# A change to a kernel

A Trainium2 kernel in raw Bass. Each change is traced through the code before it is run; then its result is given, and at the end why.

## The inputs

From the reference program:

~~~python
kernel_name = 'mk_xattn_ffn_d1_seqx_r8_81d914'
~~~

The reference program's inputs, by name, type and shape:

~~~text
x: float32 [8, 56, 128]
ctx_1024: float32 [8, 1500, 128]
mask_BxS_ik0: int32 [8, 56]
L0_xattn_Wq: float32 [128, 1024]
L0_xattn_Wkv: float32 [128, 2048]
L0_xattn_Wout: float32 [1024, 128]
L0_xattn_bout: float32 [128]
L0_ffn_w1: float32 [8, 128, 512]
L0_ffn_b1: float32 [8, 512]
L0_ffn_w2: float32 [8, 512, 128]
L0_ffn_b2: float32 [8, 128]
~~~

## The kernel

This version passes the check below. Parts that the changes do not touch are left out, as marked.

~~~python
from contextlib import ExitStack
import concourse.bass as bass
from concourse import mybir
F32 = mybir.dt.float32
F32R = mybir.dt.float32r
I32 = mybir.dt.int32
ALU = mybir.AluOpType
ACT = mybir.ActivationFunctionType
AX = mybir.AxisListType
HEADS = 16
DIM_HEAD = 64
SCALE = DIM_HEAD ** -0.5
MASK_NEG = 1000000.0
LN_EPS = 1e-5
GELU_CUBIC = 0.044715
GELU_SLOPE = 2.0 * (2.0 / 3.141592653589793) ** 0.5
P = 128
class Batch:
    def __init__(self, i, off):
        self.i, self.off, self.parity = i, off, off % 2
    def at(self, c, k):
        if self.i is None:
            return c * self.off + k
        return self.i * (2 * c) + (c * self.off + k)
    def later(self, n):
        return Batch(self.i, self.off + n)
class Tally:
    def __init__(self, per_round, rounds):
        self.per_round, self.rounds, self.n, self.i, self.start = per_round, rounds, 0, None, 0
    def enter(self, i):
        self.i, self.start = i, self.n
    def leave(self):
        assert self.n - self.start == self.per_round, (self.n - self.start, self.per_round)
        self.i, self.n = None, self.start + self.per_round * self.rounds
    def value(self, n=None):
        n = self.n if n is None else n
        return n if self.i is None else self.i * self.per_round + n
    def add(self):
        self.n += 1
        return self.value()
def wait(eng, sem, value):
    if not isinstance(value, int) or value > 0:
        eng.wait_ge(sem, value)
def xattn_ffn(nc, x_pairs, ctx, ctx_t, mask_q, wq_t, wk_t, wv_t, w_out, b_out, w1, b1_t, w2, b2, out):
    B, N, D = out.shape
    M = ctx.shape[1]
    E, _, FF = w1.shape
    TM = 12
    MT = M // TM
    Q = HEADS * N
    QT = Q // P
    CH = Q // 2
    KM = 3
    MC = M // KM
    PAIRS = B // 2
    ROUNDS = PAIRS - 1
    FT = FF // P
    HP = HEADS // 2
    TOK = 64
    RING = 3
    assert D == P and MT * TM == M and QT * P == Q and MC * KM == M and E == B and TM % RING == 0
    REFINE_AT, ATT_N_AT, CTX_HI_AT, Z_AT = (4, 1), (4, 2), (3, 2), (7, 1)
    CTXT_HI_AT = [(0, 1), (1, 1), (2, 1)]
    MAX_AT = [
# ... lines 65 to 69 left out
    QK_AT = [(0, 2), (1, 0), (1, 1), (1, 2)]
    SUM_AT, Y_AT, ZT_AT, HID_AT, OUT_AT = (3, 0), (5, 1), (8, 0), (8, 2), (11, 2)
    SUM_DRAINED = (3, 2)
    FOLD_AT = [(3, 0), (3, 1), (3, 2), (4, 0)]
    XNT_AT = (4, 1)
    SHIFT_AT = (0, 1)
    SEEDED = TM - 2
    assert all(len(m) == QT * KM and SHIFT_AT < m[0] for m in MAX_AT) and QK_AT[-1] < MAX_AT[1][0]
    FIRST_JOBS = 2 + 2 * QT * KM + 2 + 4
    ROUND_JOBS = 2 * (QT * KM + 2 + 2) + 4 + 4
    with ExitStack() as stack:
        def sb(name, shape, dt=F32):
            return stack.enter_context(nc.sbuf_tensor(name, shape, dt))
        def sem(name):
            return stack.enter_context(nc.semaphore(name))
# ... lines 85 to 101 left out
        att = sb("att", [P, Q])
        log_sum = sb("log_sum", [P, Q])
        inv_sum = sb("inv_sum", [P, Q])
        att_n = sb("att_n", [P, HEADS, P])
# ... lines 106 to 108 left out
        w_vo = sb("w_vo", [P, HEADS, P])
# ... lines 110 to 112 left out
        b2_sb = sb("b2_sb", [P, PAIRS, D])
        bout_sb = sb("bout_sb", [P, D])
        x_tok = sb("x_tok", [P, PAIRS, D])
        xn_tok = sb("xn_tok", [P, PAIRS, D])
        xn_t = sb("xn_t", [P, PAIRS, P])
        stats = sb("stats", [P, PAIRS, 6])
        meanvar = sb("meanvar", [P, PAIRS, 2])
        veps = sb("veps", [P, PAIRS])
        logv = sb("logv", [P, PAIRS])
        rstd0 = sb("rstd0", [P, PAIRS])
        corr = sb("corr", [P, PAIRS])
        rstd = sb("rstd", [P, PAIRS])
        mask_sb = sb("mask_sb", [P, B * QT], I32)
        negpen = sb("negpen", [P, B * QT])
        x1 = sb("x1", [P, D])
        x2 = sb("x2", [P, D])
        z = sb("z", [P, D])
        z_t = sb("z_t", [P, P])
        hid = sb("hid", [P, 2 * FT, TOK])
        hid_u = sb("hid_u", [P, 2 * FT, TOK])
        hid_e = sb("hid_e", [P, 2 * FT, TOK])
        out_sb = sb("out_sb", [P, D])
        ident = sb("ident", [P, P])
# ... lines 136 to 138 left out
        ps_s = stack.enter_context(nc.psum_tensor("ps_s", [P, 2, 2, 512], F32))
        ps_a = stack.enter_context(nc.psum_tensor("ps_a", [P, 2, 512], F32))
        ps_x = stack.enter_context(nc.psum_tensor("ps_x", [P, 2, 512], F32))
        x_in, wvo_in, small_in = sem("x_in"), sem("wvo_in"), sem("small_in")
        wqk_in = [sem("wqk_in_first_half"), sem("wqk_in_second_half")]
        ctxt_in, ctx_in, ffn_in, out_stored = sem("ctxt_in"), sem("ctx_in"), sem("ffn_in"), sem("out_stored")
# ... lines 145 to 153 left out
        job_ready, job_free = sem("job_ready"), sem("job_free")
        inv_ready, att_n_ready = sem("inv_ready"), sem("att_n_ready")
        var_ready, rstd_ready, z_ready = sem("var_ready"), sem("rstd_ready"), sem("z_ready")
        gelu_in_ready, gelu_exp_ready, gelu_ready = sem("gelu_in_ready"), sem("gelu_exp_ready"), sem("gelu_ready")
        gelu_capped, sigmoid_ready = sem("gelu_capped"), sem("sigmoid_ready")
        vec_step, act_step = sem("vec_step"), sem("act_step")
        block = stack.enter_context(nc.Block())
        def half(t):
            return t.rearrange("p (c q) -> p c q", c=2)
        def folded_heads(w, n):
            return w[:, :, :].rearrange("p (j r) d -> p r j d", r=2)[:, n % 2, 4 * (n // 2):4 * (n // 2) + 4, :]
        def queries_of(bank):
            return bank[:, 0:8 * N].rearrange("p (k e n) -> p k e n", k=4, e=2)
        def tokens_of(pair):
            return pair.pick(xn_t).rearrange("p (e n) -> p e n", e=2)[:, :, 0:N]
        def qk_columns(j):
            return qk[:, :, j * 4 * N:(j + 1) * 4 * N].rearrange("p e (k n) -> p k e n", n=N)
        def new_jobs():
            return Tally(ROUND_JOBS, ROUNDS)
        @block.sync
        def _(sp):
# ... lines 175 to 178 left out
            def load_batch(b):
                n = b.at(1, 0)
                wait(sp, ctxt_lo_ready, b.at(KM, 0))
                sp.dma_start(ctxt_raw[:, :], ctx_t[bass.ds(n, 1), :, :].rearrange("a d m -> d (a m)")).then_inc(ctxt_in, 16)
                wait(sp, ctx_lo_ready, b.at(KM, 0))
                sp.dma_start(ctx_raw[0:MT, :, :], ctx[bass.ds(n, 1), :, :].rearrange("a (t p) d -> p (a t) d", t=TM)).then_inc(ctx_in, 16)
            def load_experts(i):
                sp.dma_start(w1_sb[:, :, :], w1[bass.ds(i * 2, 2), :, :].rearrange("e d f -> d e f")).then_inc(ffn_in, 16)
                for e in range(2):
                    sp.dma_start(w2_sb[:, e, :, :], w2[bass.ds(i * 2 + e, 1), :, :].rearrange("a (t p) d -> p (a t) d", p=P)).then_inc(ffn_in, 16)
            def store_pair(i, drained):
                sp.wait_ge(job_free, drained)
                for e in range(2):
                    sp.dma_start(out[bass.ds(i * 2 + e, 1), :, :].rearrange("a n d -> (a n) d"),
                                 out_sb[TOK * e:TOK * e + N, :]).then_inc(out_stored, 16)
                sp.wait_ge(out_stored, 32 * i + 32)
            load_batch(Batch(None, 0))
            sp.dma_start(mask_sb[:, :], mask_q).then_inc(small_in, 16)
            sp.dma_start(b1_sb[:, :], b1_t).then_inc(small_in, 16)
            sp.dma_start(b2_sb[:, :, :], b2).then_inc(small_in, 16)
            sp.dma_start(bout_sb[:, :], b_out).then_inc(small_in, 16)
            sp.dma_start(wvo_raw[:, 0], wv_t).then_inc(wvo_in, 16)
# ... lines 201 to 209 left out
            load_batch(Batch(None, B - 1))
            store_pair(ROUNDS - 1, FIRST_JOBS + ROUNDS * ROUND_JOBS)
            load_experts(ROUNDS)
            store_pair(ROUNDS, FIRST_JOBS + ROUNDS * ROUND_JOBS + 2 + 2 + 2 + 4)
        @block.tensor
        def _(pe):
            jobs = new_jobs()
            def job():
                wait(pe, job_free, jobs.value(jobs.n - 1))
                bank = jobs.n % 2
                jobs.add()
                return ps_x[:, bank, :]
# ... lines 222 to 270 left out
            def probs_ctx(b, t, between=None):
                u = b.parity
                pe.wait_ge(ex_lo_ready, b.at(TM, t + 1))
                if t == 0:
                    pe.wait_ge(ctx_lo_ready, b.at(KM, KM))
                    wait(pe, att_ready, b.at(1, 0))
                terms = [(ctx_hi, ex_hi), (ctx_hi, ex_lo), (ctx_lo, ex_hi)]
                for n, (a, e) in enumerate(terms):
                    if n == 2 and between is not None:
                        between()
                    for c in range(2):
                        mm = nc.tensor.matmul(ps_a[:, c, 0:CH], a[0:MT, u, t, :], e[0:MT, t % RING, c * CH:(c + 1) * CH],
                                              start=(t == 0 and n == 0), stop=(t == TM - 1 and n == 2))
                mm.then_inc(pv_done, 1)
# ... lines 285 to 289 left out
            def sum_jobs(b):
                pe.wait_ge(ex_summed, b.at(TM - 1, TM - 1))
                for c in range(2):
                    nc.tensor.matmul(job()[:, 0:CH], ones[0:MT, :], ex_sum[0:MT, b.parity, c * CH:(c + 1) * CH],
                                     start=True, stop=True).then_inc(job_ready, 1)
            def y_job(pair):
                bank = job()
                pe.wait_ge(att_n_ready, pair.at_pair(1, 2) + 1)
                for h in range(HEADS):
                    mm = nc.tensor.matmul(bank[:, 0:D], att_n[:, h, :], w_vo[:, h, :], start=(h == 0), stop=(h == HEADS - 1))
                mm.then_inc(job_ready, 1)
            zt_drained = [None]
            def zt_job(pair):
                bank = job()
                pe.wait_ge(z_ready, pair.at_pair(1))
                nc.tensor.transpose(bank[:, 0:P], z[:, :], ident[:, :]).then_inc(job_ready, 1)
                zt_drained[0] = jobs.value()
            def hidden_job(pair):
                bank = job()
                pe.wait_ge(job_free, zt_drained[0])
                pe.wait_ge(ffn_in, pair.at_pair(1, 48))
                for e in range(2):
                    for f in range(FT):
                        g = e * FT + f
                        mm = nc.tensor.matmul(bank[:, g * TOK:(g + 1) * TOK], w1_sb[:, e, f * P:(f + 1) * P],
                                              z_t[:, e * TOK:(e + 1) * TOK], start=True, stop=True)
                mm.then_inc(job_ready, 1)
            def out_job(pair):
                bank = job()
                pe.wait_ge(gelu_ready, pair.at_pair(1))
                for e in range(2):
                    for f in range(FT):
                        mm = nc.tensor.matmul(bank[e * TOK:(e + 1) * TOK, 0:D], hid[:, e * FT + f, :], w2_sb[:, e, f, :],
                                              start=(f == 0), stop=(f == FT - 1))
                mm.then_inc(job_ready, 1)
            def iteration(b, prepare=True, pair=None):
                def jobs_at(at):
                    if at == SHIFT_AT:
                        for c in range(2):
                            shift_rows(job()[:, 0:CH], P, c, start=True).then_inc(job_ready, 1)
                    if b.off == 0 and at in FOLD_AT:
                        fold_vo_job(FOLD_AT.index(at))
                    if b.off == 0 and at == XNT_AT:
                        xnt_job(1, PAIRS, 2)
                    if b.off == 1 and at in QK_AT:
                        queries(job(), QK_AT.index(at), tokens_of(Pair(b.i, 1))).then_inc(job_ready, 1)
                    if b.off > 0 and at == SUM_AT:
                        sum_jobs(b.later(-1))
                    if prepare and at in MAX_AT[b.parity]:
                        k, t = divmod(MAX_AT[b.parity].index(at), QT)
                        if t == 0:
                            pe.wait_ge(ctxt_hi_ready, b.later(1).at(KM, k + 1))
                        if (k, t) == (0, 0):
                            pe.wait_ge(qk_hi_ready, b.later(1).at(1, 0))
                        max_job(b.later(1), k, t)
                    if pair is not None:
                        for place, do in ((Y_AT, y_job), (ZT_AT, zt_job), (HID_AT, hidden_job), (OUT_AT, out_job)):
                            if at == place:
                                do(pair)
                for t in range(TM):
                    scores(b, t, lambda: jobs_at((t, 0)))
                    jobs_at((t, 1))
                    if t >= 2:
                        probs_ctx(b, t - 2, lambda: jobs_at((t, 2)))
                    elif b.off > 0:
                        probs_ctx(b.later(-1), TM - 2 + t, lambda: jobs_at((t, 2)))
                    else:
                        jobs_at((t, 2))
# ... lines 358 to 389 left out
                iteration(Batch(i, 2), pair=Pair(i))
            jobs.leave()
            last = Batch(None, B - 1)
            iteration(last, prepare=False)
            for t in range(TM - 2, TM):
                probs_ctx(last, t)
            sum_jobs(last)
            pair = Pair(None, ROUNDS)
            y_job(pair)
            zt_job(pair)
            hidden_job(pair)
            out_job(pair)
        @block.scalar
        def _(act):
# ... lines 404 to 425 left out
            def att_out(b):
                act.wait_ge(pv_done, b.at(TM, TM))
                act.wait_ge(att_n_ready, b.at(1, 1))
                nc.scalar.copy(half(att[:, :]), ps_a[:, :, 0:CH]).then_inc(att_ready, 1)
            def inverse_sums(b):
                act.wait_ge(att_n_ready, b.at(1, 1))
                logs = []
                for c in range(2):
                    n = jobs.n
                    jobs.add()
                    act.wait_ge(job_ready, jobs.value(n + 1))
                    nc.scalar.activation(log_sum[:, c * CH:(c + 1) * CH], ps_x[:, n % 2, 0:CH], ACT.Ln).then_inc(act_step, 1)
                    logs.append(steps.add())
                for c in range(2):
                    cols = slice(c * CH, (c + 1) * CH)
                    act.wait_ge(act_step, logs[c])
                    nc.scalar.activation(inv_sum[:, cols], log_sum[:, cols], ACT.Exp, scale=-1.0).then_inc(inv_ready, 1)
            def inverse_std(first, end, value):
                act.wait_ge(var_ready, value)
                nc.scalar.activation(logv[:, first:end], veps[:, first:end], ACT.Ln).then_inc(act_step, 1)
                act.wait_ge(act_step, steps.add())
                nc.scalar.activation(rstd0[:, first:end], logv[:, first:end], ACT.Exp, scale=-0.5).then_inc(rstd_ready, 1)
            def gelu_exp(pair):
                act.wait_ge(gelu_in_ready, pair.at_pair(1))
                nc.scalar.activation(hid_e[:, :, :], hid_u[:, :, :], ACT.Exp, scale=-GELU_SLOPE).then_inc(gelu_exp_ready, 1)
            def gelu_sigmoid(pair):
                act.wait_ge(gelu_capped, pair.at_pair(1))
                nc.scalar.activation(hid_e[:, :, :], hid_u[:, :, :], ACT.Ln, bias=1.0).then_inc(act_step, 1)
                act.wait_ge(act_step, steps.add())
                nc.scalar.activation(hid_u[:, :, :], hid_e[:, :, :], ACT.Exp, scale=-1.0).then_inc(sigmoid_ready, 1)
            def iteration(b, prepare=True, pair=None):
                for t in range(TM):
                    if t == 0:
                        jobs.n += 2
                    if b.off == 1 and t == QK_AT[-1][0] + 1:
                        jobs.n += len(QK_AT)
                        act.wait_ge(job_free, jobs.value())
                        qk_hi_part(b.later(1))
                    if t == SUM_AT[0] and b.off > 0:
                        jobs.n += sum(at < SUM_AT for at in MAX_AT[b.parity]) if prepare else 0
                        inverse_sums(b.later(-1))
                        jobs.n += sum(at > SUM_AT for at in MAX_AT[b.parity]) if prepare else 0
                        jobs.n += 4 if pair is not None else 0
                    if pair is not None:
                        if t == Y_AT[0] + 1:
                            inverse_std(0, 1, pair.at_pair(3))
                        if t == HID_AT[0] + 2:
                            gelu_exp(pair)
                        if t == HID_AT[0] + 3:
                            gelu_sigmoid(pair)
                    exponentials(b, t)
                    if prepare and b.parity == 0 and t == 0:
                        qk_hi_part(b.later(1))
                    if t == 1 and b.off > 0:
                        att_out(b.later(-1))
                    if t + 2 < TM:
                        seed(b, t + 2)
            def drain_fold(n):
                act.wait_ge(fold_filled, n + 1)
                nc.scalar.copy(folded_heads(w_qk, n), ps_a[:, n % 2, :].rearrange("p (j d) -> p j d", d=P)).then_inc(fold_drained, 1)
            def drain_queries(j):
                act.wait_ge(qk_filled, j + 1)
                src = queries_of(ps_s[:, j // 2, j % 2, :])
                cols = slice(j * 4 * N, (j + 1) * 4 * N)
                nc.scalar.copy(qk_hi[:, 0, cols].rearrange("p (k n) -> p k n", n=N), src[:, :, 0, :])
                nc.scalar.copy(qk_columns(j), src).then_inc(qk_drained, 1)
            nc.scalar.preload_act_table_set("natural_log_exp_and_others")
            inverse_std(0, 1, 1)
            drain_fold(0)
            drain_fold(1)
            inverse_std(1, PAIRS, 2)
            drain_queries(0)
            drain_queries(1)
            drain_fold(2)
# ... lines 500 to 512 left out
            jobs.leave()
            steps.leave()
            last = Batch(None, B - 1)
            iteration(last, prepare=False)
            att_out(last)
            inverse_sums(last)
            pair = Pair(None, ROUNDS)
            inverse_std(0, 1, pair.at_pair(3))
            gelu_exp(pair)
            gelu_sigmoid(pair)
        @block.vector
        def _(dve):
# ... lines 525 to 527 left out
            def step(ins):
                ins.then_inc(vec_step, 1)
                dve.wait_ge(vec_step, steps.add())
            def filled():
                n = jobs.n
                dve.wait_ge(job_ready, jobs.value(n + 1))
                jobs.add()
                return ps_x[:, n % 2, :]
            def lo_part(b, t):
                slot = t % RING
                dve.wait_ge(ex_hi_ready, b.at(TM, t + 1))
                wait(dve, pv_done, b.at(TM, t - RING + 1))
                nc.vector.tensor_tensor(ex_lo[0:MT, slot, :], ex[0:MT, slot, :], ex_hi[0:MT, slot, :].bitcast(F32),
                                        ALU.subtract).then_inc(ex_lo_ready, 1)
            def max_part(k, t):
                nc.vector.tensor_reduce(chunk_max[:, k, t:t + 1], filled()[:, 0:MC], AX.X, ALU.max).then_inc(job_free, 1)
# ... lines 544 to 554 left out
            def ctxt_hi_chunk(b, k):
                dve.wait_ge(ctxt_in, b.at(16, 16))
                nc.vector.tensor_copy(ctxt_hi[:, b.parity, k * MC:(k + 1) * MC], ctxt_raw[:, k * MC:(k + 1) * MC]).then_inc(ctxt_hi_ready, 1)
            def ctx_hi_chunk(b, k):
                dve.wait_ge(ctx_in, b.at(16, 16))
                tiles = slice(k * TM // KM, (k + 1) * TM // KM)
                nc.vector.tensor_copy(ctx_hi[0:MT, b.parity, tiles, :], ctx_raw[0:MT, tiles, :]).then_inc(ctx_hi_ready, 1)
            def drain_sums(b):
                for c in range(2):
                    bank = filled()
                    cols = slice(c * CH, (c + 1) * CH)
                    dve.wait_ge(inv_ready, b.at(2, c + 1))
                    nc.vector.tensor_tensor(log_sum[:, cols], bank[:, 0:CH], inv_sum[:, cols], ALU.mult).then_inc(job_free, 1)
                drained[0] = jobs.value()
            def refine_inverse(b):
                dve.wait_ge(job_free, drained[0])
                step(nc.vector.scalar_tensor_tensor(out=inv_sum[:, :], in0=log_sum[:, :], scalar=2.0, in1=inv_sum[:, :],
                                                    op0=ALU.subtract, op1=ALU.mult, reverse0=True))
            def normalise_att(b):
                dve.wait_ge(att_ready, b.at(1, 1))
                nc.vector.tensor_tensor(att_n[:, :, TOK * b.parity:TOK * b.parity + N],
                                        att[:, :].rearrange("p (h n) -> p h n", n=N),
                                        inv_sum[:, :].rearrange("p (h n) -> p h n", n=N), ALU.mult).then_inc(att_n_ready, 1)
            def refine_rstd(first, end, value):
                c = slice(first, end)
                dve.wait_ge(rstd_ready, value)
                step(nc.vector.tensor_tensor(corr[:, c], veps[:, c], rstd0[:, c], ALU.mult))
                step(nc.vector.tensor_tensor(rstd[:, c], corr[:, c], rstd0[:, c], ALU.mult))
                step(nc.vector.tensor_scalar(corr[:, c], rstd[:, c], -0.5, 1.5, ALU.mult, ALU.add))
                step(nc.vector.tensor_tensor(rstd[:, c], corr[:, c], rstd0[:, c], ALU.mult))
            def residual(pair):
                bank = filled()
                nc.vector.tensor_tensor(x1[:, :], bank[:, 0:D], pair.pick(x_tok), ALU.add).then_inc(job_free, 1)
                dve.wait_ge(job_free, jobs.value())
                step(nc.vector.bn_stats(stats[:, 0, :], x1[:, :]))
                nc.vector.tensor_tensor(x2[:, :], x1[:, :], pair.pick(b2_sb), ALU.add)
                step(nc.vector.bn_aggr(meanvar[:, 0, :], stats[:, 0, :]))
                nc.vector.tensor_scalar(veps[:, 0:1], meanvar[:, 0, 1:2], LN_EPS, None, ALU.add).then_inc(var_ready, 1)
            def normalise(pair):
                refine_rstd(0, 1, pair.at_pair(3))
                nc.vector.tensor_scalar(z[:, :], x1[:, :], meanvar[:, 0, 0:1], rstd[:, 0:1], ALU.subtract, ALU.mult).then_inc(z_ready, 1)
            def z_transposed():
                nc.vector.tensor_copy(z_t[:, :], filled()[:, 0:P]).then_inc(job_free, 1)
            def hidden(pair):
                bank = filled()
                n = 2 * FT
                b1 = b1_sb[:, pair.off * n:(pair.off + 1) * n] if pair.i is None else b1_sb[:, bass.ds(pair.i * n, n)]
                nc.vector.tensor_tensor(hid[:, :, :], bank.rearrange("p (g n) -> p g n", n=TOK),
                                        b1.unsqueeze(2).to_broadcast([P, n, TOK]), ALU.add).then_inc(job_free, 1)
                dve.wait_ge(job_free, jobs.value())
                step(nc.vector.scalar_tensor_tensor(out=hid_e[:, :, :], in0=hid[:, :, :], scalar=GELU_CUBIC, in1=hid[:, :, :],
                                                    op0=ALU.mult, op1=ALU.mult))
                nc.vector.scalar_tensor_tensor(out=hid_u[:, :, :], in0=hid_e[:, :, :], scalar=1.0, in1=hid[:, :, :],
                                               op0=ALU.add, op1=ALU.mult).then_inc(gelu_in_ready, 1)
            def gelu_cap(pair):
                dve.wait_ge(gelu_exp_ready, pair.at_pair(1))
                nc.vector.tensor_scalar(hid_u[:, :, :], hid_e[:, :, :], 2.0 ** 63, None, ALU.min).then_inc(gelu_capped, 1)
            def gelu(pair):
                dve.wait_ge(sigmoid_ready, pair.at_pair(1))
                nc.vector.tensor_tensor(hid[:, :, :], hid[:, :, :], hid_u[:, :, :], ALU.mult).then_inc(gelu_ready, 1)
            def output(pair):
                nc.vector.tensor_tensor(out_sb[:, :], filled()[:, 0:D], x2[:, :], ALU.add).then_inc(job_free, 1)
            def folded(n):
                nc.vector.tensor_copy(folded_heads(w_vo, n), filled().rearrange("p (j d) -> p j d", d=P)).then_inc(job_free, 1)
            def xn_transposed(first, end):
                nc.vector.tensor_copy(xn_t[:, first:end, :].rearrange("p i n -> p (i n)"),
                                      filled()[:, 0:(end - first) * P]).then_inc(job_free, 1)
            def iteration(b, prepare=True, pair=None):
                def drain(at):
                    if at == SHIFT_AT:
                        wait(dve, seeded, b.at(SEEDED, 0))
                        for c in range(2):
                            nc.vector.tensor_copy(shift_row[:, c * CH:(c + 1) * CH], filled()[:, 0:CH]).then_inc(job_free, 1)
                    if b.off == 0 and at in FOLD_AT:
                        folded(FOLD_AT.index(at))
                    if b.off == 0 and at == XNT_AT:
                        xn_transposed(1, PAIRS)
                    if b.off == 1 and at in QK_AT:
                        if at == QK_AT[0]:
                            dve.wait_ge(qk_lo_ready, b.at(2, 2))
                        nc.vector.tensor_copy(qk_columns(QK_AT.index(at)), queries_of(filled())).then_inc(job_free, 1)
                    if b.off > 0 and at == SUM_DRAINED:
                        drain_sums(b.later(-1))
                    if prepare and at in MAX_AT[b.parity]:
                        max_part(*divmod(MAX_AT[b.parity].index(at), QT))
                    if pair is not None:
                        if at == Y_AT:
                            residual(pair)
                        if at == ZT_AT:
                            z_transposed()
                        if at == HID_AT:
                            hidden(pair)
                        if at == OUT_AT:
                            output(pair)
                def between(at):
                    if prepare and at in CTXT_HI_AT:
                        ctxt_hi_chunk(b.later(1), CTXT_HI_AT.index(at))
                    if b.off > 0 and at == REFINE_AT:
                        refine_inverse(b.later(-1))
                    if b.off > 0 and at == ATT_N_AT:
                        normalise_att(b.later(-1))
                    if prepare and at == CTX_HI_AT:
                        for k in range(KM):
                            ctx_hi_chunk(b.later(1), k)
                    if pair is not None and at == Z_AT:
                        normalise(pair)
                    if pair is not None and at == (HID_AT[0] + 2, 1):
                        gelu_cap(pair)
                    if pair is not None and at == (HID_AT[0] + 3, 1):
                        gelu(pair)
                    if prepare and at == (TM - 1, 1):
                        shifts(b.later(1))
                    if b.off == 0 and at == (0, 3):
                        for i in range(PAIRS):
                            nc.vector.tensor_tensor(x_tok[:, i, :], x_tok[:, i, :], bout_sb[:, :], ALU.add)
                for t in range(TM):
                    drain((t, 0))
                    between((t, 0))
                    if t > 0:
                        lo_part(b, t - 1)
                    elif b.off > 0:
                        lo_part(b.later(-1), TM - 1)
                    between((t, 1))
                    drain((t, 1))
                    between((t, 2))
                    drain((t, 2))
                    between((t, 3))
            def statistics(first, end):
# ... lines 683 to 686 left out
                for i in range(first, end):
                    nc.vector.bn_aggr(meanvar[:, i, :], stats[:, i, :]).then_inc(vec_step, 1)
                    steps.add()
                dve.wait_ge(vec_step, steps.value())
                nc.vector.tensor_scalar(veps[:, first:end], meanvar[:, first:end, 1], LN_EPS, None, ALU.add).then_inc(var_ready, 1)
            def norm_x(first, end, value):
                refine_rstd(first, end, value)
                for i in range(first, end):
                    ins = nc.vector.tensor_scalar(xn_tok[:, i, :], x_tok[:, i, :], meanvar[:, i, 0:1], rstd[:, i:i + 1],
                                                  ALU.subtract, ALU.mult)
                ins.then_inc(xn_ready, 1)
# ... lines 698 to 722 left out
            jobs.leave()
            steps.leave()
            last = Batch(None, B - 1)
            iteration(last, prepare=False)
            lo_part(last, TM - 1)
            drain_sums(last)
            refine_inverse(last)
            normalise_att(last)
            pair = Pair(None, ROUNDS)
            residual(pair)
            normalise(pair)
            z_transposed()
            hidden(pair)
            gelu_cap(pair)
            gelu(pair)
# ... lines 738 to 765 left out
            def iteration(b, prepare=True):
                for t in range(TM):
                    if t > 0:
                        add_tile(b, t)
                    if b.off == 0 and t == FOLD_AT[-1][0] + 2:
                        pool.wait_ge(job_free, FIRST_JOBS - 1 - sum(at > FOLD_AT[-1] for at in MAX_AT[0]))
                        nc.gpsimd.memset(att_n[:, :, :], 0.0).then_inc(att_n_ready, 1)
                    late = 2 if b.parity == 1 else 0
                    if prepare and t - late in (1, 2):
                        qk_lo_chunk(b.later(1), t - late - 1)
                    if prepare and 3 <= t - late < 3 + KM:
                        ctxt_lo_chunk(b.later(1), t - late - 3)
                    if prepare and 8 <= t < 8 + KM:
                        ctx_lo_chunk(b.later(1), t - 8)
# ... lines 780 to 792 left out
                iteration(Batch(i, 2))
            iteration(Batch(None, B - 1), prepare=False)
class Pair:
    def __init__(self, i, off=0):
        self.i, self.off = i, off
    def at_pair(self, k, c=1):
        return c * (self.off + k) if self.i is None else self.i * c + c * (self.off + k)
    def pick(self, t):
        return t[:, self.off, :] if self.i is None else t[:, bass.ds(self.i + self.off, 1), :].rearrange("p a d -> p (a d)")
def kernel(x, ctx_1024, mask_BxS_ik0, L0_xattn_Wq, L0_xattn_Wkv, L0_xattn_Wout, L0_xattn_bout,
           L0_ffn_w1, L0_ffn_b1, L0_ffn_w2, L0_ffn_b2):
    import numpy as np
    import concourse.bacc as bacc
    from concourse.bass_utils import run_bass_kernel_spmd
    x, ctx, mask, wq, wkv, wout, bout, w1, b1, w2, b2 = (
        np.asarray(a) for a in (x, ctx_1024, mask_BxS_ik0, L0_xattn_Wq, L0_xattn_Wkv, L0_xattn_Wout, L0_xattn_bout,
                                L0_ffn_w1, L0_ffn_b1, L0_ffn_w2, L0_ffn_b2))
    B, N, D = x.shape
    inner = wq.shape[1]
    tok = 64
    by_pairs = lambda w: w.reshape(inner // P, P, D).transpose(1, 0, 2)
    mask_q = np.tile(mask, (1, HEADS)).reshape(B, -1, P).transpose(2, 0, 1).reshape(P, -1)
    b2_tok = np.zeros((P, B // 2, D), b2.dtype)
    for e in range(2):
        b2_tok[tok * e:tok * e + tok] = b2[e::2][None]
    x_pairs = np.zeros((P, B // 2, D), x.dtype)
    for e in range(2):
        x_pairs[tok * e:tok * e + N] = x[e::2].transpose(1, 0, 2)
    arrays = {
        "x": x_pairs, "ctx": ctx, "ctx_t": ctx.transpose(0, 2, 1), "mask_q": mask_q,
        "wq_t": by_pairs(wq.T), "wk_t": by_pairs(wkv[:, :inner].T), "wv_t": by_pairs(wkv[:, inner:].T), "w_out": by_pairs(wout),
        "b_out": np.broadcast_to(bout[None], (P, D)),
        "w1": w1, "b1_t": b1.reshape(-1, P).T, "w2": w2, "b2": b2_tok,
    }
    arrays = {f"in_{k}": np.ascontiguousarray(a) for k, a in arrays.items()}
    nc = bacc.Bacc("TRN2", target_bir_lowering=False, num_devices=1)
    args = [nc.dram_tensor(k, a.shape, mybir.dt.from_np(a.dtype), kind="ExternalInput").ap() for k, a in arrays.items()]
    out = nc.dram_tensor("out_y", (B, N, D), F32, kind="ExternalOutput").ap()
    xattn_ffn(nc, *args, out)
    r = run_bass_kernel_spmd(nc, [arrays], core_ids=[0])
    return r.results[0]["out_y"]
~~~

## The check

Each version is built for the chip and then run in the instruction-level simulator with its race detector on. The run must end, and the outputs must be finite and agree with the reference within bounds. A version can fail by a data race, a semaphore race, a deadlock, NaN or inf, wrong values, a read of memory that it has not written, or a refusal by the build. The simulator fills memory that was never written with NaN and refuses most reads of bytes that still belong to an earlier tile.

## Change 1, to the kernel above

~~~diff
--- before.py
+++ after.py
@@ -186,12 +186,14 @@
                 sp.dma_start(w1_sb[:, :, :], w1[bass.ds(i * 2, 2), :, :].rearrange("e d f -> d e f")).then_inc(ffn_in, 16)
                 for e in range(2):
                     sp.dma_start(w2_sb[:, e, :, :], w2[bass.ds(i * 2 + e, 1), :, :].rearrange("a (t p) d -> p (a t) d", p=P)).then_inc(ffn_in, 16)
+            def store_batch(i, e):
+                sp.dma_start(out[bass.ds(i * 2 + e, 1), :, :].rearrange("a n d -> (a n) d"),
+                             out_sb[TOK * e:TOK * e + N, :]).then_inc(out_stored, 16)
             def store_pair(i, drained):
                 sp.wait_ge(job_free, drained)
                 for e in range(2):
-                    sp.dma_start(out[bass.ds(i * 2 + e, 1), :, :].rearrange("a n d -> (a n) d"),
-                                 out_sb[TOK * e:TOK * e + N, :]).then_inc(out_stored, 16)
-                sp.wait_ge(out_stored, 32 * i + 32)
+                    store_batch(i, e)
+                sp.wait_ge(out_stored, i * 32 + 32)
             load_batch(Batch(None, 0))
             sp.dma_start(mask_sb[:, :], mask_q).then_inc(small_in, 16)
             sp.dma_start(b1_sb[:, :], b1_t).then_inc(small_in, 16)
@@ -210,7 +212,10 @@
             load_batch(Batch(None, B - 1))
             store_pair(ROUNDS - 1, FIRST_JOBS + ROUNDS * ROUND_JOBS)
             load_experts(ROUNDS)
-            store_pair(ROUNDS, FIRST_JOBS + ROUNDS * ROUND_JOBS + 2 + 2 + 2 + 4)
+            for e, drained in enumerate((2 + 2 + 4, 2 + 2 + 4 + 2 + 4)):
+                sp.wait_ge(job_free, FIRST_JOBS + ROUNDS * ROUND_JOBS + drained)
+                store_batch(ROUNDS, e)
+            sp.wait_ge(out_stored, 32 * PAIRS)
         @block.tensor
         def _(pe):
             jobs = new_jobs()
@@ -294,21 +299,24 @@
                                      start=True, stop=True).then_inc(job_ready, 1)
             def y_job(pair):
                 bank = job()
-                pe.wait_ge(att_n_ready, pair.at_pair(1, 2) + 1)
                 for h in range(HEADS):
-                    mm = nc.tensor.matmul(bank[:, 0:D], att_n[:, h, :], w_vo[:, h, :], start=(h == 0), stop=(h == HEADS - 1))
+                    if h == 0 or h == HP and pair.half == 1:
+                        pe.wait_ge(att_n_ready, (pair.at_pair(1, 2) if pair.half is None else B - 1 + pair.half + h // HP) + 1)
+                    mm = nc.tensor.matmul(bank[pair.tokens(), 0:D], att_n[:, h, pair.tokens()], w_vo[:, h, :],
+                                          start=(h == 0), stop=(h == HEADS - 1))
                 mm.then_inc(job_ready, 1)
             zt_drained = [None]
             def zt_job(pair):
                 bank = job()
                 pe.wait_ge(z_ready, pair.at_pair(1))
-                nc.tensor.transpose(bank[:, 0:P], z[:, :], ident[:, :]).then_inc(job_ready, 1)
+                tokens = pair.tokens()
+                nc.tensor.transpose(bank[:, tokens], z[tokens, :], ident[tokens, tokens]).then_inc(job_ready, 1)
                 zt_drained[0] = jobs.value()
             def hidden_job(pair):
                 bank = job()
                 pe.wait_ge(job_free, zt_drained[0])
                 pe.wait_ge(ffn_in, pair.at_pair(1, 48))
-                for e in range(2):
+                for e in pair.experts():
                     for f in range(FT):
                         g = e * FT + f
                         mm = nc.tensor.matmul(bank[:, g * TOK:(g + 1) * TOK], w1_sb[:, e, f * P:(f + 1) * P],
@@ -317,7 +325,7 @@
             def out_job(pair):
                 bank = job()
                 pe.wait_ge(gelu_ready, pair.at_pair(1))
-                for e in range(2):
+                for e in pair.experts():
                     for f in range(FT):
                         mm = nc.tensor.matmul(bank[e * TOK:(e + 1) * TOK, 0:D], hid[:, e * FT + f, :], w2_sb[:, e, f, :],
                                               start=(f == 0), stop=(f == FT - 1))
@@ -390,11 +398,11 @@
                 iteration(Batch(i, 2), pair=Pair(i))
             jobs.leave()
             last = Batch(None, B - 1)
-            iteration(last, prepare=False)
+            iteration(last, prepare=False, pair=Pair(None, ROUNDS, half=0))
             for t in range(TM - 2, TM):
                 probs_ctx(last, t)
             sum_jobs(last)
-            pair = Pair(None, ROUNDS)
+            pair = Pair(None, ROUNDS, half=1)
             y_job(pair)
             zt_job(pair)
             hidden_job(pair)
@@ -430,29 +438,39 @@
             def inverse_sums(b):
                 act.wait_ge(att_n_ready, b.at(1, 1))
                 logs = []
-                for c in range(2):
+                def logarithm(c):
                     n = jobs.n
                     jobs.add()
                     act.wait_ge(job_ready, jobs.value(n + 1))
                     nc.scalar.activation(log_sum[:, c * CH:(c + 1) * CH], ps_x[:, n % 2, 0:CH], ACT.Ln).then_inc(act_step, 1)
                     logs.append(steps.add())
-                for c in range(2):
+                def inverse(c):
                     cols = slice(c * CH, (c + 1) * CH)
                     act.wait_ge(act_step, logs[c])
                     nc.scalar.activation(inv_sum[:, cols], log_sum[:, cols], ACT.Exp, scale=-1.0).then_inc(inv_ready, 1)
-            def inverse_std(first, end, value):
+                logarithm(0)
+                if b.off == B - 1:
+                    inverse(0)
+                    logarithm(1)
+                else:
+                    logarithm(1)
+                    inverse(0)
+                inverse(1)
+            def inverse_std(rows, first, end, value):
                 act.wait_ge(var_ready, value)
-                nc.scalar.activation(logv[:, first:end], veps[:, first:end], ACT.Ln).then_inc(act_step, 1)
+                nc.scalar.activation(logv[rows, first:end], veps[rows, first:end], ACT.Ln).then_inc(act_step, 1)
                 act.wait_ge(act_step, steps.add())
-                nc.scalar.activation(rstd0[:, first:end], logv[:, first:end], ACT.Exp, scale=-0.5).then_inc(rstd_ready, 1)
+                nc.scalar.activation(rstd0[rows, first:end], logv[rows, first:end], ACT.Exp, scale=-0.5).then_inc(rstd_ready, 1)
             def gelu_exp(pair):
                 act.wait_ge(gelu_in_ready, pair.at_pair(1))
-                nc.scalar.activation(hid_e[:, :, :], hid_u[:, :, :], ACT.Exp, scale=-GELU_SLOPE).then_inc(gelu_exp_ready, 1)
+                g = pair.tokens(2 * FT)
+                nc.scalar.activation(hid_e[:, g, :], hid_u[:, g, :], ACT.Exp, scale=-GELU_SLOPE).then_inc(gelu_exp_ready, 1)
             def gelu_sigmoid(pair):
                 act.wait_ge(gelu_capped, pair.at_pair(1))
-                nc.scalar.activation(hid_e[:, :, :], hid_u[:, :, :], ACT.Ln, bias=1.0).then_inc(act_step, 1)
+                g = pair.tokens(2 * FT)
+                nc.scalar.activation(hid_e[:, g, :], hid_u[:, g, :], ACT.Ln, bias=1.0).then_inc(act_step, 1)
                 act.wait_ge(act_step, steps.add())
-                nc.scalar.activation(hid_u[:, :, :], hid_e[:, :, :], ACT.Exp, scale=-1.0).then_inc(sigmoid_ready, 1)
+                nc.scalar.activation(hid_u[:, g, :], hid_e[:, g, :], ACT.Exp, scale=-1.0).then_inc(sigmoid_ready, 1)
             def iteration(b, prepare=True, pair=None):
                 for t in range(TM):
                     if t == 0:
@@ -468,7 +486,7 @@
                         jobs.n += 4 if pair is not None else 0
                     if pair is not None:
                         if t == Y_AT[0] + 1:
-                            inverse_std(0, 1, pair.at_pair(3))
+                            inverse_std(pair.tokens(), 0, 1, pair.at_pair(3))
                         if t == HID_AT[0] + 2:
                             gelu_exp(pair)
                         if t == HID_AT[0] + 3:
@@ -490,10 +508,10 @@
                 nc.scalar.copy(qk_hi[:, 0, cols].rearrange("p (k n) -> p k n", n=N), src[:, :, 0, :])
                 nc.scalar.copy(qk_columns(j), src).then_inc(qk_drained, 1)
             nc.scalar.preload_act_table_set("natural_log_exp_and_others")
-            inverse_std(0, 1, 1)
+            inverse_std(slice(0, P), 0, 1, 1)
             drain_fold(0)
             drain_fold(1)
-            inverse_std(1, PAIRS, 2)
+            inverse_std(slice(0, P), 1, PAIRS, 2)
             drain_queries(0)
             drain_queries(1)
             drain_fold(2)
@@ -513,11 +531,11 @@
             jobs.leave()
             steps.leave()
             last = Batch(None, B - 1)
-            iteration(last, prepare=False)
+            iteration(last, prepare=False, pair=Pair(None, ROUNDS, half=0))
             att_out(last)
             inverse_sums(last)
-            pair = Pair(None, ROUNDS)
-            inverse_std(0, 1, pair.at_pair(3))
+            pair = Pair(None, ROUNDS, half=1)
+            inverse_std(pair.tokens(), 0, 1, pair.at_pair(3))
             gelu_exp(pair)
             gelu_sigmoid(pair)
         @block.vector
@@ -559,61 +577,69 @@
                 dve.wait_ge(ctx_in, b.at(16, 16))
                 tiles = slice(k * TM // KM, (k + 1) * TM // KM)
                 nc.vector.tensor_copy(ctx_hi[0:MT, b.parity, tiles, :], ctx_raw[0:MT, tiles, :]).then_inc(ctx_hi_ready, 1)
-            def drain_sums(b):
-                for c in range(2):
-                    bank = filled()
-                    cols = slice(c * CH, (c + 1) * CH)
-                    dve.wait_ge(inv_ready, b.at(2, c + 1))
-                    nc.vector.tensor_tensor(log_sum[:, cols], bank[:, 0:CH], inv_sum[:, cols], ALU.mult).then_inc(job_free, 1)
+            def drain_sum(b, c):
+                bank = filled()
+                cols = slice(c * CH, (c + 1) * CH)
+                dve.wait_ge(inv_ready, b.at(2, c + 1))
+                nc.vector.tensor_tensor(log_sum[:, cols], bank[:, 0:CH], inv_sum[:, cols], ALU.mult).then_inc(job_free, 1)
                 drained[0] = jobs.value()
-            def refine_inverse(b):
+            def refine_inverse(first=0, end=HEADS):
+                cols = slice(first * N, end * N)
                 dve.wait_ge(job_free, drained[0])
-                step(nc.vector.scalar_tensor_tensor(out=inv_sum[:, :], in0=log_sum[:, :], scalar=2.0, in1=inv_sum[:, :],
+                step(nc.vector.scalar_tensor_tensor(out=inv_sum[:, cols], in0=log_sum[:, cols], scalar=2.0, in1=inv_sum[:, cols],
                                                     op0=ALU.subtract, op1=ALU.mult, reverse0=True))
-            def normalise_att(b):
+            def normalise_att(b, first=0, end=HEADS):
+                cols = slice(first * N, end * N)
                 dve.wait_ge(att_ready, b.at(1, 1))
-                nc.vector.tensor_tensor(att_n[:, :, TOK * b.parity:TOK * b.parity + N],
-                                        att[:, :].rearrange("p (h n) -> p h n", n=N),
-                                        inv_sum[:, :].rearrange("p (h n) -> p h n", n=N), ALU.mult).then_inc(att_n_ready, 1)
-            def refine_rstd(first, end, value):
+                nc.vector.tensor_tensor(att_n[:, first:end, TOK * b.parity:TOK * b.parity + N],
+                                        att[:, cols].rearrange("p (h n) -> p h n", n=N),
+                                        inv_sum[:, cols].rearrange("p (h n) -> p h n", n=N), ALU.mult).then_inc(att_n_ready, 1)
+            def refine_rstd(rows, first, end, value):
                 c = slice(first, end)
                 dve.wait_ge(rstd_ready, value)
-                step(nc.vector.tensor_tensor(corr[:, c], veps[:, c], rstd0[:, c], ALU.mult))
-                step(nc.vector.tensor_tensor(rstd[:, c], corr[:, c], rstd0[:, c], ALU.mult))
-                step(nc.vector.tensor_scalar(corr[:, c], rstd[:, c], -0.5, 1.5, ALU.mult, ALU.add))
-                step(nc.vector.tensor_tensor(rstd[:, c], corr[:, c], rstd0[:, c], ALU.mult))
+                step(nc.vector.tensor_tensor(corr[rows, c], veps[rows, c], rstd0[rows, c], ALU.mult))
+                step(nc.vector.tensor_tensor(rstd[rows, c], corr[rows, c], rstd0[rows, c], ALU.mult))
+                step(nc.vector.tensor_scalar(corr[rows, c], rstd[rows, c], -0.5, 1.5, ALU.mult, ALU.add))
+                step(nc.vector.tensor_tensor(rstd[rows, c], corr[rows, c], rstd0[rows, c], ALU.mult))
             def residual(pair):
+                r = pair.tokens()
                 bank = filled()
-                nc.vector.tensor_tensor(x1[:, :], bank[:, 0:D], pair.pick(x_tok), ALU.add).then_inc(job_free, 1)
+                nc.vector.tensor_tensor(x1[r, :], bank[r, 0:D], pair.pick(x_tok)[r], ALU.add).then_inc(job_free, 1)
                 dve.wait_ge(job_free, jobs.value())
-                step(nc.vector.bn_stats(stats[:, 0, :], x1[:, :]))
-                nc.vector.tensor_tensor(x2[:, :], x1[:, :], pair.pick(b2_sb), ALU.add)
-                step(nc.vector.bn_aggr(meanvar[:, 0, :], stats[:, 0, :]))
-                nc.vector.tensor_scalar(veps[:, 0:1], meanvar[:, 0, 1:2], LN_EPS, None, ALU.add).then_inc(var_ready, 1)
+                step(nc.vector.bn_stats(stats[r, 0, :], x1[r, :]))
+                nc.vector.tensor_tensor(x2[r, :], x1[r, :], pair.pick(b2_sb)[r], ALU.add)
+                step(nc.vector.bn_aggr(meanvar[r, 0, :], stats[r, 0, :]))
+                nc.vector.tensor_scalar(veps[r, 0:1], meanvar[r, 0, 1:2], LN_EPS, None, ALU.add).then_inc(var_ready, 1)
             def normalise(pair):
-                refine_rstd(0, 1, pair.at_pair(3))
-                nc.vector.tensor_scalar(z[:, :], x1[:, :], meanvar[:, 0, 0:1], rstd[:, 0:1], ALU.subtract, ALU.mult).then_inc(z_ready, 1)
-            def z_transposed():
-                nc.vector.tensor_copy(z_t[:, :], filled()[:, 0:P]).then_inc(job_free, 1)
+                r = pair.tokens()
+                refine_rstd(r, 0, 1, pair.at_pair(3))
+                nc.vector.tensor_scalar(z[r, :], x1[r, :], meanvar[r, 0, 0:1], rstd[r, 0:1], ALU.subtract, ALU.mult).then_inc(z_ready, 1)
+            def z_transposed(pair):
+                r = pair.tokens()
+                nc.vector.tensor_copy(z_t[:, r], filled()[:, r]).then_inc(job_free, 1)
             def hidden(pair):
-                bank = filled()
+                bank = filled().rearrange("p (g n) -> p g n", n=TOK)
                 n = 2 * FT
+                g = pair.tokens(n)
                 b1 = b1_sb[:, pair.off * n:(pair.off + 1) * n] if pair.i is None else b1_sb[:, bass.ds(pair.i * n, n)]
-                nc.vector.tensor_tensor(hid[:, :, :], bank.rearrange("p (g n) -> p g n", n=TOK),
-                                        b1.unsqueeze(2).to_broadcast([P, n, TOK]), ALU.add).then_inc(job_free, 1)
+                nc.vector.tensor_tensor(hid[:, g, :], bank[:, g, :], b1.unsqueeze(2).to_broadcast([P, n, TOK])[:, g, :],
+                                        ALU.add).then_inc(job_free, 1)
                 dve.wait_ge(job_free, jobs.value())
-                step(nc.vector.scalar_tensor_tensor(out=hid_e[:, :, :], in0=hid[:, :, :], scalar=GELU_CUBIC, in1=hid[:, :, :],
+                step(nc.vector.scalar_tensor_tensor(out=hid_e[:, g, :], in0=hid[:, g, :], scalar=GELU_CUBIC, in1=hid[:, g, :],
                                                     op0=ALU.mult, op1=ALU.mult))
-                nc.vector.scalar_tensor_tensor(out=hid_u[:, :, :], in0=hid_e[:, :, :], scalar=1.0, in1=hid[:, :, :],
+                nc.vector.scalar_tensor_tensor(out=hid_u[:, g, :], in0=hid_e[:, g, :], scalar=1.0, in1=hid[:, g, :],
                                                op0=ALU.add, op1=ALU.mult).then_inc(gelu_in_ready, 1)
             def gelu_cap(pair):
                 dve.wait_ge(gelu_exp_ready, pair.at_pair(1))
-                nc.vector.tensor_scalar(hid_u[:, :, :], hid_e[:, :, :], 2.0 ** 63, None, ALU.min).then_inc(gelu_capped, 1)
+                g = pair.tokens(2 * FT)
+                nc.vector.tensor_scalar(hid_u[:, g, :], hid_e[:, g, :], 2.0 ** 63, None, ALU.min).then_inc(gelu_capped, 1)
             def gelu(pair):
                 dve.wait_ge(sigmoid_ready, pair.at_pair(1))
-                nc.vector.tensor_tensor(hid[:, :, :], hid[:, :, :], hid_u[:, :, :], ALU.mult).then_inc(gelu_ready, 1)
+                g = pair.tokens(2 * FT)
+                nc.vector.tensor_tensor(hid[:, g, :], hid[:, g, :], hid_u[:, g, :], ALU.mult).then_inc(gelu_ready, 1)
             def output(pair):
-                nc.vector.tensor_tensor(out_sb[:, :], filled()[:, 0:D], x2[:, :], ALU.add).then_inc(job_free, 1)
+                r = pair.tokens()
+                nc.vector.tensor_tensor(out_sb[r, :], filled()[r, 0:D], x2[r, :], ALU.add).then_inc(job_free, 1)
             def folded(n):
                 nc.vector.tensor_copy(folded_heads(w_vo, n), filled().rearrange("p (j d) -> p j d", d=P)).then_inc(job_free, 1)
             def xn_transposed(first, end):
@@ -634,14 +660,15 @@
                             dve.wait_ge(qk_lo_ready, b.at(2, 2))
                         nc.vector.tensor_copy(qk_columns(QK_AT.index(at)), queries_of(filled())).then_inc(job_free, 1)
                     if b.off > 0 and at == SUM_DRAINED:
-                        drain_sums(b.later(-1))
+                        for c in range(2):
+                            drain_sum(b.later(-1), c)
                     if prepare and at in MAX_AT[b.parity]:
                         max_part(*divmod(MAX_AT[b.parity].index(at), QT))
                     if pair is not None:
                         if at == Y_AT:
                             residual(pair)
                         if at == ZT_AT:
-                            z_transposed()
+                            z_transposed(pair)
                         if at == HID_AT:
                             hidden(pair)
                         if at == OUT_AT:
@@ -650,7 +677,7 @@
                     if prepare and at in CTXT_HI_AT:
                         ctxt_hi_chunk(b.later(1), CTXT_HI_AT.index(at))
                     if b.off > 0 and at == REFINE_AT:
-                        refine_inverse(b.later(-1))
+                        refine_inverse()
                     if b.off > 0 and at == ATT_N_AT:
                         normalise_att(b.later(-1))
                     if prepare and at == CTX_HI_AT:
@@ -690,7 +717,7 @@
                 dve.wait_ge(vec_step, steps.value())
                 nc.vector.tensor_scalar(veps[:, first:end], meanvar[:, first:end, 1], LN_EPS, None, ALU.add).then_inc(var_ready, 1)
             def norm_x(first, end, value):
-                refine_rstd(first, end, value)
+                refine_rstd(slice(0, P), first, end, value)
                 for i in range(first, end):
                     ins = nc.vector.tensor_scalar(xn_tok[:, i, :], x_tok[:, i, :], meanvar[:, i, 0:1], rstd[:, i:i + 1],
                                                   ALU.subtract, ALU.mult)
@@ -723,15 +750,16 @@
             jobs.leave()
             steps.leave()
             last = Batch(None, B - 1)
-            iteration(last, prepare=False)
+            iteration(last, prepare=False, pair=Pair(None, ROUNDS, half=0))
             lo_part(last, TM - 1)
-            drain_sums(last)
-            refine_inverse(last)
-            normalise_att(last)
-            pair = Pair(None, ROUNDS)
+            for c in range(2):
+                drain_sum(last, c)
+                refine_inverse(c * HP, (c + 1) * HP)
+                normalise_att(last, c * HP, (c + 1) * HP)
+            pair = Pair(None, ROUNDS, half=1)
             residual(pair)
             normalise(pair)
-            z_transposed()
+            z_transposed(pair)
             hidden(pair)
             gelu_cap(pair)
             gelu(pair)
@@ -793,12 +821,17 @@
                 iteration(Batch(i, 2))
             iteration(Batch(None, B - 1), prepare=False)
 class Pair:
-    def __init__(self, i, off=0):
-        self.i, self.off = i, off
+    def __init__(self, i, off=0, half=None):
+        self.i, self.off, self.half = i, off, half
     def at_pair(self, k, c=1):
-        return c * (self.off + k) if self.i is None else self.i * c + c * (self.off + k)
+        later = 1 if self.half == 1 else 0
+        return c * (self.off + k) + later if self.i is None else self.i * c + c * (self.off + k)
     def pick(self, t):
         return t[:, self.off, :] if self.i is None else t[:, bass.ds(self.i + self.off, 1), :].rearrange("p a d -> p (a d)")
+    def tokens(self, width=P):
+        return slice(0, width) if self.half is None else slice(self.half * width // 2, (self.half + 1) * width // 2)
+    def experts(self):
+        return (0, 1) if self.half is None else (self.half,)
 def kernel(x, ctx_1024, mask_BxS_ik0, L0_xattn_Wq, L0_xattn_Wkv, L0_xattn_Wout, L0_xattn_bout,
            L0_ffn_w1, L0_ffn_b1, L0_ffn_w2, L0_ffn_b2):
     import numpy as np
~~~

### Trace

1. Hunks, in order.
- Sync: `store_batch(i, e)` is split out. The last pair's stores wait on `job_free` at base+8 and base+14 (base = FIRST_JOBS + ROUNDS*ROUND_JOBS), then on `out_stored` 32*PAIRS.
- Tensor: `y_job`, `zt_job`, `hidden_job` and `out_job` take halves through `pair.tokens()` and `pair.experts()`. The `att_n_ready` wait moves into the head loop.
- Tensor, Scalar, Vector tails: the last iteration runs `Pair(None, ROUNDS, half=0)`, and the tail runs `half=1`.
- Scalar: `inverse_sums` is reordered for the last batch; `inverse_std` gets rows; the gelu steps get `g` slices.
- Vector: `drain_sum`, `refine_inverse` and `normalise_att` work per column half; the residual, normalise, z, hidden, gelu and output steps are sliced.
- `Pair`: `half`, `tokens`, `experts`, and `at_pair` adds 1 when `half == 1`.

2. Job numbers. The last iteration has `prepare=False`, so the tensor queue makes 2 shift jobs at (0,1), 2 sum jobs at (3,0), then y, zt, hidden and out. That is 8. The tail adds 2 sums and 4 pair jobs, 14 in all. Scalar counts 2 at t=0, 2 inside `inverse_sums`, then `jobs.n += 4 if pair is not None else 0`, which also lands on 8. Vector calls `filled()` in the same order. Store waits of 8 and 14 match the two `output` increments; the tail's `output` call lies in a part left out.

3. `att_n_ready`. One memset plus one increment per batch gives B after batch B-2, since that batch is normalised at (4,2) of the last iteration. Half 0 waits on `B - 1 + 0 + 0 + 1` = B at h=0. The last batch now increments twice, to B+1 and B+2. Half 1 waits on B+1 at h=0 and B+2 at h=HP=8, matching heads 0..7 and 8..15. Closed.

4. Does half 0 in `y_job` read columns that the last batch writes? Batch B-2 has parity 0, tokens 0..63; batch B-1 writes from 64 up. `tokens()` for half 0 is `slice(0, 64)`. The ranges are disjoint. The output is partitions 0..63, or 64..127 for half 1, both quadrant starts, with 64 columns of `att_n` as the stationary operand.

5. The reordered inverse. For the last batch Scalar runs Ln(0), Exp(0), Ln(1), Exp(1). Exp(0) waits on `logs[0]`, Exp(1) on `logs[1]`. Vector's `drain_sum(last, 0)` waits on `inv_ready` 2(B-1)+1 and overwrites only `log_sum` columns 0..CH-1, after Exp(0) has read them. `refine_inverse(0, HP)` covers `slice(0, 8*N)`, which is CH wide, while Scalar may be writing the second half of `inv_sum`. Nothing overlaps. The first sum's PSUM bank is handed on only after `job_free` from that drain, and the tail's `y_job` reuses that bank while the second drain reads the other one.

6. Transpose and partial rows. Half 1 transposes `z[64:128, :]` with `ident[64:128, 64:128]` into `bank[:, 64:128]`; the identity's diagonal block is itself an identity. `z_transposed` copies the same columns into `z_t`, and `hidden_job` reads `z_t` columns e*64..e*64+63. For expert 1 those are the columns written. In `hidden`, `g` is 0..FT-1 or FT..2*FT-1, the same `g = e * FT + f` that the matmul fills. No unwritten bytes are read. Each Vector op's operands either all start at partition 0 or all start at partition 64, so its inputs share a quadrant, as the Trainium skill's VectorE page advises.

7. Output reuse. Can half 0's `output` overwrite `out_sb` before pair ROUNDS-1 is stored? Sync waits on `out_stored` inside `store_pair(ROUNDS - 1, ...)`, then issues `load_experts(ROUNDS)`. Half 0's `hidden_job` waits on `ffn_in` 48*PAIRS, so its out job follows that store. The later store of rows 0..N-1 and the write of rows 64..127 touch different rows. This closes.

8. Now each `at_pair` value with `half=1`, where `return c * (self.off + k) + later` adds exactly 1.
- `z_ready`, `gelu_in_ready`, `gelu_exp_ready`, `gelu_capped`, `sigmoid_ready`, `gelu_ready`: PAIRS for half 0, PAIRS+1 for half 1. Each producer increments once per call, and there is one extra call. These agree.
- `var_ready` and `rstd_ready` via `at_pair(3)`: two start-up increments plus one per call give PAIRS+2 and PAIRS+3. These agree.
- `ffn_in` via `pe.wait_ge(ffn_in, pair.at_pair(1, 48))`: half 0 gives 48*(ROUNDS+1) = 48*PAIRS. Half 1 gives 48*PAIRS + 1.

9. Can `ffn_in` reach 48*PAIRS + 1? `load_experts` issues one w1 DMA and two w2 DMAs, each `.then_inc(ffn_in, 16)`, so 48 per pair. The final printed call is `load_experts(ROUNDS)`; the first pairs' calls fall in sync lines left out. The waits for pair i are 48*(i+1), one expert load per pair, so the last load brings the total to 48*PAIRS. After it sync only stores, incrementing `out_stored`. No second load serves half 1, because both experts of the pair arrive in the one call. DMA increments come in sixteens, as the Trainium skill's DMA page states, so an odd target one above the final total stays out of reach.

10. What follows on the tensor queue: half 1's `hidden_job` follows `job()` and `pe.wait_ge(job_free, zt_drained[0])`, both satisfiable, and then stays at `ffn_in`. No `job_ready` follows for that job, so Vector's `hidden` waits in `filled()`. Scalar then waits on `gelu_in_ready`, and sync on `job_free` base+14. None of these queues adds to `ffn_in`. The cycle has no exit on any schedule.

11. Could half 0 stall or race earlier? Its waits are on the semaphores of the in-loop pair, which likewise runs y at (5,1) through out at (11,2), with the values B, PAIRS, PAIRS+2 and 48*PAIRS of steps 3 and 8, all supplied. For the pair's own steps, parity 1 in place of 0 changes only which `att_n` columns are written at (4,2), settled in step 4. `scores`, `seed` and `exponentials` are left out and carry no changed line.

12. Weighing. The sliced accesses and the reordered inverse close. The one fault is certain: `later` adds 1 to a DMA-counted wait, giving 48*PAIRS + 1 against a final 48*PAIRS. The forecast is that the run reaches half 1's `hidden_job` in the tail and hangs there.

Verdict before the run: it deadlocks (chance of passing: 3 in 100).

### Result

The version deadlocked.

~~~text
DeadlockException: Deadlock detected!
simulate(): machine quiescent with 30 timeline(s) still parked — deadlock:
  core 0 I-1593: parked on SemWait { wait: SyncWait { sync_type: semaphore, id: 107, ant_name: Some("ffn_in"), wait_mode: sem_ge_imm, wait_value: Some(193), wait_reg: None }, receive_overhead_ns: 29 }
  core 0 I-164: parked on SemWait { wait: SyncWait { sync_type: semaphore, id: 132, ant_name: Some("job_free"), wait_mode: sem_ge_imm, wait_value: Some(238), wait_reg: None }, receive_overhead_ns: 0 }
  core 0 I-2229: parked on SemWait { wait: SyncWait { sync_type: semaphore, id: 138, ant_name: Some("gelu_in_ready"), wait_mode: sem_ge_imm, wait_value: Some(5), wait_reg: None }, receive_overhead_ns: 8 }
  core 0 I-3119: parked on SemWait { wait: SyncWait { sync_type: semaphore, id: 131, ant_name: Some("job_ready"), wait_mode: sem_ge_imm, wait_value: Some(237), wait_reg: None }, receive_overhead_ns: 7 }
[cut]
~~~

## Trying a fix

Step 9 found this: I-1593 is half 1's `ffn_in` wait, for 193 = 48*4 + 1 against a final 192. The printed waits for 238, 5 and 237 are its followers; the list is cut. `later` must count only per-call producers, those with `c == 1`.

~~~diff
--- before.py
+++ after.py
@@ -825,5 +825,5 @@
         self.i, self.off, self.half = i, off, half
     def at_pair(self, k, c=1):
-        later = 1 if self.half == 1 else 0
+        later = 1 if self.half == 1 and c == 1 else 0
         return c * (self.off + k) + later if self.i is None else self.i * c + c * (self.off + k)
     def pick(self, t):
~~~

Half 1 now waits for 48*4 = 192 on `ffn_in`, which half 0 already reached. The other halved waits have `c == 1` and keep their extra one; `at_pair(1, 2)` is used only where `half` is None. The expert loads serve both halves, so no data wait is lost. The tail after `hidden_job` has not yet run: gelu, the out job and the last store could hide a fault, though their rows, groups and counts of 13 and 14 jobs agree. Chance of passing: 93 in 100.

The patched version passed the check.

The run confirms that the `ffn_in` wait was the only fault that the check met: half 1's tail ran to its end and the outputs agreed. It was not run on a chip. The final 192 rests partly on expert loads in left-out sync lines. The patch cures the fault, adds no order and gives up no part of the change. The wait in `hidden_job` could be mended instead, with 48*PAIRS as its target for the last pair's second half. No run tested the hunks of the change one by one.

## Why change 1 failed

The rule comes from the code: a wait above its semaphore's final total never ends. The added count suits semaphores whose producers run once more for the second half; `load_experts` does not, since one call brings both experts.

Before the change the last pair had one `hidden_job`, whose target was exactly the total of the expert loads.

A chip would hang too (not run); the Trainium skill's hang page lists unsatisfiable semaphore waits among the causes.

The trace in hindsight. The forecast was right, by the true cause. Steps 8 and 9 decide the case, and they hold. Step 10 names the right followers, but its word "cycle" is wrong: the parked queues form a chain that ends at the `ffn_in` wait, and that wait depends on no other queue, since all the expert loads have already counted. The sync queue does add to `ffn_in`, through `load_experts`, but it has no such call left after `load_experts(ROUNDS)`.

Step 9's loads for the first pairs sit in left-out sync lines and were inferred from the waits; the park on `ffn_in` and the pass of the patched version fit that inference. The patched version keeps every other line of the change, so its pass in the simulator bears out the half slices, the `att_n_ready` counts and the reordered inverse of steps 3 to 7 as a whole, though none was tested alone.

To carry over. When a helper that computes wait values gains an offset for one extra producer call, recompute it for every caller that scales the count, above all a semaphore counted in DMA increments whose producer did not gain a call.
